# A change to a kernel

A Trainium2 kernel in raw Bass for eight cores. Each change is traced through the code before it is run; then its result is given, and at the end why.

## The inputs

The reference program's inputs, by name, type and shape, before any split over the cores:

~~~text
L0_attn_x: float32 [16, 2048, 1024]
L0_attn_conv_w: float32 [1024, 7]
L0_attn_norm1_w: float32 [1024]
L0_attn_norm2_w: float32 [1024]
L0_attn_Wdecay: float32 [1024, 1024]
L0_attn_bdecay: float32 [1024]
L0_attn_Wgate: float32 [1024, 1024]
L0_attn_bgate: float32 [1024]
L0_attn_state_scale: float32 []
L0_attn_Wk: float32 [1024, 256]
L0_attn_M: float32 [256, 256]
L0_attn_Wmem: float32 [256, 1024]
L0_attn_mem_scale: float32 []
L0_attn_Wc: float32 [3072, 1024]
L0_attn_bc: float32 [1024]
L0_attn_Wup: float32 [1024, 4096]
L0_attn_Wg: float32 [1024, 4096]
L0_attn_Wdown: float32 [4096, 1024]
L0_ffn_gate_W: float32 [1024, 8]
L0_ffn_W1: float32 [8, 1024, 512]
L0_ffn_b1: float32 [8, 512]
L0_ffn_W2: float32 [8, 512, 1024]
L0_ffn_b2: float32 [8, 1024]
L0_ffn_Ws1: float32 [1024, 512]
L0_ffn_bs1: float32 [512]
L0_ffn_Ws2: float32 [512, 1024]
L0_ffn_bs2: float32 [1024]
L0_ffn_route_scale: float32 []
~~~

## The kernel

This version passes the check below. Parts that the changes do not touch are left out, as marked.

~~~python
import numpy as np
from collections import Counter
from contextlib import ExitStack
import concourse.bass as bass
import concourse.mybir as mybir
from concourse.bass_utils import run_bass_kernel_spmd
F32 = mybir.dt.float32
BF16 = mybir.dt.bfloat16
I32 = mybir.dt.int32
AF = mybir.ActivationFunctionType
ALU = mybir.AluOpType
AX = mybir.AxisListType
P = 128
T = 2048
NSEQ = 2
D = 1024
DC = D // P
FT = 512
NF = T // FT
NTILE = T // P
TPF = FT // P
DM = 256
DF = 4096
E = 8
H = 512
HP = 8
NT = NSEQ * NTILE
NB = NSEQ * NF
FC = DF // P
NCH = 24
RING = 5
KB = 1024
TJ = NTILE * 2 + 7
NJ = NSEQ * TJ
TJ4 = (TJ + 3) // 4 * 4
SB0 = 16512
ROUTE_AT = 4
ROUTE_STEPS = 15
RANK_AT = ROUTE_AT + 3
TOK_AT = ROUTE_AT + ROUTE_STEPS
SUM_AT = TJ + 5
UNITS = [("zz", 0), ("zz", 1), ("zz", 2), ("k", 0), ("zz", 3), ("zz", 4), ("h2", 0), ("zz", 5), ("h2", 1),
         ("zz", 6), ("zz", 7)]
MIX = [(0, 0, 16), (1, 0, 10), (0, 16, 18), (1, 10, 18), (2, 0, 18), (3, 0, 9), (3, 9, 18)]
LOC_AT = {2: (0, 0), 3: (0, 2), 5: (1, 0), 6: (1, 2)}
NXG = 4
IN_TURN = [(tt, step) for tt in range(TPF) for step in range(5)]
SKEWED = sorted(IN_TURN, key=lambda p: (2 * p[0] + p[1], p[0]))
class Waits:
    def __init__(self, eng):
        self.eng = eng
        self.seen = {}
    def wait_ge(self, sem, value):
        if value > self.seen.get(sem.name, 0):
            self.eng.wait_ge(sem, value)
            self.seen[sem.name] = value
class Chain:
    def __init__(self, w, sem):
        self.w = w
        self.sem = sem
        self.n = 0
    def step(self, inst):
        self.n += 1
        inst.then_inc(self.sem, 1)
    def sync(self):
        if self.n:
            self.w.wait_ge(self.sem, self.n)
class Region:
    def __init__(self, nc, base):
        self.nc = nc
        self.at = base
    def take(self, name, shape, dt=F32):
        size = 2 if dt == BF16 else 4
        n = size * int(np.prod(shape[1:]))
        t = self.nc.alloc_sbuf_tensor_at(name, list(shape), dt, offset=self.at)
        self.at += (n + 31) // 32 * 32
        assert self.at <= 229344, (name, self.at)
        return t
def build():
    nc = bass.Bass("TRN2", target_bir_lowering=False)
    def din(name, shape, dt=F32):
        return nc.dram_tensor(name, list(shape), dt, kind="ExternalInput").ap()
    x_in = din("x", [NSEQ, T, D])
    y_out = nc.dram_tensor("y", [NSEQ, T, D], F32, kind="ExternalOutput").ap()
    Wdecay = din("Wdecay", [D, D]); Wgate = din("Wgate", [D, D])
    Wk = din("Wk", [D, DM]); M_i = din("M", [DM, DM]); Wmem = din("Wmem", [DM, D])
    Wc = din("Wc", [3 * D, D])
    Wg = din("Wg", [D, DF]); Wup = din("Wup", [D, DF]); Wdown = din("Wdown", [DF, D])
    W1 = din("W1", [E, D, H]); W2 = din("W2", [E, H, D])
    Ws1 = din("Ws1", [D, H]); Ws2 = din("Ws2", [H, D])
    gateW = din("gateW", [D, E])
    n1w_i = din("n1w_c", [P, DC]); n2w_i = din("n2w_c", [P, DC])
    bd_i = din("bd_c", [P, DC]); bg_i = din("bg_c", [P, DC])
    cw_i = din("cw_cols", [P, DC * 7])
    bc_i = din("bc_all", [P, D]); bs1_i = din("bs1_c", [P, 4])
    b1_i = din("b1z", [P, H]); b2_i = din("b2s", [E + 1, D])
    ss_i = din("ss", [P, 1]); ms_i = din("ms", [P, 1]); rs_i = din("rs", [P, 1])
    def scratch(name, shape, dt):
        return nc.dram_tensor(name, shape, dt, kind="Internal").ap()
    scr_w = scratch("scr_w", [NCH, P, 4096], BF16)
# ... lines 101 to 107 left out
    def const(name, a):
        return nc.inline_tensor(np.ascontiguousarray(a, dtype=np.float32), name).ap()
# ... lines 110 to 112 left out
    prow_i = const("prow_i", np.tile(np.arange(P) - P, (P, 1)))
    wrev_i = const("wrev_i", np.tile(np.arange(E, 0, -1), (P, 1)))
    mask_i = const("mask_i", np.tile(np.arange(E * NTILE) % NTILE > 0, (P, 1)))
    full_i = const("full_i", np.tile(np.arange(2 * NTILE) * P, (P, 1)))
    jrow_i = const("jrow_i", np.tile(np.arange(TJ4), (P, 1)))
    es = ExitStack()
    with es:
        def sem(name):
            return es.enter_context(nc.semaphore(name))
        keep = Region(nc, SB0)
        eye_f = keep.take("eye_f", [P, P])
        at_eye = keep.at
        eye_b = keep.take("eye_b", [P, P], BF16)
        eye_s = keep.take("eye_s", [P, 1, 32])
# ... lines 127 to 133 left out
        carA = keep.take("carA", [P, DC]); carC = keep.take("carC", [P, DC])
        at_st = keep.at
        S1c = keep.take("S1c", [P, NT]); R1c = keep.take("R1c", [P, NT])
        NMSc = keep.take("NMSc", [P, NT]); NMRc = keep.take("NMRc", [P, NT])
# ... lines 138 to 140 left out
        ve = keep.take("ve", [P, 2, TPF]); neghalf = keep.take("neghalf", [P, TPF])
        at_gt = keep.at
        tri = keep.take("tri", [P, P], BF16); ones_p = keep.take("ones_p", [P, P], BF16)
        gateW_b = keep.take("gateW_b", [P, DC, E], BF16)
# ... lines 145 to 148 left out
        GT = Region(nc, at_gt).take("GT", [E + 1, 8 * P], BF16)
        assert at_gt + 2 * KB <= keep.at
        TOK = [keep.take(f"TOK{s}", [P, TJ], I32) for s in range(NSEQ)]
        rt = Region(nc, at_st)
        DST = [rt.take(f"DST{s}", [P, TJ], I32) for s in range(NSEQ)]
        assert rt.at <= at_st + 4 * 4 * NT
        bs1c = keep.take("bs1c", [P, 4]); b2s = keep.take("b2s", [E + 1, D], BF16)
        b1z = keep.take("b1z", [P, H], BF16)
# ... lines 157 to 160 left out
        TE = [keep.take(f"TE{s}", [P, TJ4], I32) for s in range(NSEQ)]
        GF = [keep.take(f"GF{s}", [P, NTILE, E + 1], BF16) for s in range(NSEQ)]
        mvo = keep.take("mvo", [P, 2, 2]); ro = keep.take("ro", [P, 2, 1]); nmo = keep.take("nmo", [P, 2, 1])
        top = keep.at
        ab = Region(nc, top)
        WdV = ab.take("WdV", [P, DC, D], BF16); WgV = ab.take("WgV", [P, DC, D], BF16)
        at_wk = ab.at
        WkV = ab.take("WkV", [P, DC, DM], BF16)
        diags = ab.take("diags", [P, DC * 7, 32], BF16)
        ab.at = max(ab.at, top + 50 * KB)
        at_wc = ab.at
        Wc1V = ab.take("Wc1V", [P, DC, D], BF16); Wc2V = ab.take("Wc2V", [P, DC, D], BF16)
        at_y = ab.at
        YV = ab.take("YV", [P, 2, D], BF16)
        bcb = ab.take("bcb", [P, D])
        at_tmp = ab.at
        hT = ab.take("hT", [P, DC, HP + FT], BF16)
        dk = [ab.take(f"dk{i}", [P, 1 + FT]) for i in range(2)]
# ... lines 179 to 184 left out
        stT = ab.take("stT", [P, DC, FT], BF16)
        at_h2 = ab.at
        h2 = ab.take("h2", [P, TPF, D], BF16)
        h2Tst = ab.take("h2Tst", [P, DC, FT], BF16)
        XT = Region(nc, ab.at).take("XT", [P, DC, DM], BF16)
        hn = ab.take("hn", [P, TPF, D], BF16)
        at_xr = ab.at
        xr = ab.take("xr", [P, 8, D])
        WmV = ab.take("WmV", [P, 2, D], BF16); M_b = ab.take("M_b", [P, 2, DM], BF16)
        Wc3V = Region(nc, at_h2).take("Wc3V", [P, DC, D], BF16)
        rg = Region(nc, top)
        ring = [rg.take(f"ring{i}", [P, 4096], BF16) for i in range(RING)]
        h2Tin = [rg.take(f"h2Tin{i}", [P, DC, FT], BF16) for i in range(2)]
        assert h2Tin[1] is not None and top + 48 * KB <= at_wc
        at_g = rg.at
        gT = rg.take("gT", [P, FC, FT], BF16)
        at_z = rg.at
        zb = rg.take("zb", [P, TPF, D]); xb = rg.take("xb", [P, 2, D])
        at_s = rg.at
        slu = [rg.take(f"slu{i}", [P, FT]) for i in range(2)]
        xnr = rg.take("xnr", [P, TPF, D], BF16)
        xnT = rg.take("xnT", [P, DC, FT], BF16)
        at_b = rg.at
        xg = [rg.take(f"xg{i}", [P, D], BF16) for i in range(NXG)]
        at_c = rg.at
        Ws1V = rg.take("Ws1V", [P, DC, H], BF16)
        xs = [rg.take(f"xs{i}", [P, DC, FT], BF16) for i in range(2)]
        at_p = rg.at + 2 * KB
        page_at = [at_p + 8 * KB * i for i in range(4)]
        page_at += [top + 40 * KB, top + 48 * KB]
        page_at += [top + 8 * KB * i for i in (2, 3, 4, 0, 1)]
        page_at += [at_g + 16 * KB, at_g + 24 * KB] + [at_z + 8 * KB * i for i in range(3)]
        page = [Region(nc, a).take(f"page{i}", [P, E * H], BF16) for i, a in enumerate(page_at)]
        rt = Region(nc, at_g)
        hsT = [rt.take(f"hsT{i}", [P, 4, FT], BF16) for i in range(4)]
        rt = Region(nc, at_s)
        xgT = [rt.take(f"xgT{i}", [P, DC, P], BF16) for i in range(2)]
        yev = [rt.take(f"yev{i}", [P, D]) for i in range(2)]
        Ws2V = rt.take("Ws2V", [P, 4, D], BF16)
        assert rt.at <= at_b
        rt = Region(nc, at_c)
        yb1 = [rt.take(f"yb1_{i}", [P, D]) for i in range(3)]
        yb2 = [rt.take(f"yb2_{i}", [P, D]) for i in range(2)]
        at_hg = rt.at
        hg = rt.take("hg", [P, H], BF16)
        hgT = rt.take("hgT", [P, 4, P], BF16)
        x1b = rt.take("x1b", [P, D])
        assert rt.at <= at_p
        yb1L = [Region(nc, page_at[3 + i]).take(f"yb1L_{i}", [P, D]) for i in range(5)]
        yb2L = [Region(nc, page_at[3 + i] + 4 * KB).take(f"yb2L_{i}", [P, D]) for i in range(5)]
        Ws1L = Region(nc, page_at[2]).take("Ws1L", [P, DC, H], BF16)
        xsL = [Region(nc, page_at[i]).take(f"xsL{i}", [P, DC, FT], BF16) for i in range(2)]
        x1L = [Region(nc, at_c + 4 * KB * i).take(f"x1L_{i}", [P, D]) for i in range(5)]
        xsP = Region(nc, page_at[4]).take("xsP", [P, DC, FT], BF16)
        rt = Region(nc, at_c)
        sc = rt.take("sc", [P, NTILE, E]); oh1 = rt.take("oh1", [P, NTILE, E]); oh2 = rt.take("oh2", [P, NTILE, E])
        t1 = rt.take("t1", [P, NTILE, E]); t2 = rt.take("t2", [P, NTILE, E])
        m1 = rt.take("m1", [P, NTILE, 1]); m2 = rt.take("m2", [P, NTILE, 1]); mx = rt.take("mx", [P, NTILE, 1])
        picks = rt.take("picks", [P, E, NTILE], BF16)
        rk = rt.take("rk", [P, 2, E * NTILE]); cum = rt.take("cum", [P, E, NTILE]); base = rt.take("base", [P, E, NTILE])
        over = rt.take("over", [P, E, NTILE]); nt = rt.take("nt", [P, E, 1]); incl = rt.take("incl", [P, E, 1])
        past = rt.take("past", [P, TJ4, E]); tj = rt.take("tj", [P, TJ4])
        assert rt.at <= at_c + 8 * KB
        rt = Region(nc, at_c)
        onp = rt.take("onp", [P, 2 * NTILE, P], BF16)
# ... lines 250 to 253 left out
        dest = rt.take("dest", [P, TJ]); spare = rt.take("spare", [P, TJ]); held = rt.take("held", [P, TJ])
        assert rt.at <= at_hg
        pp = [es.enter_context(nc.psum_tensor(f"pp{i}", [P, 1024], F32)) for i in range(4)]
        def bank(b):
            return pp[b // 2][:, (b % 2) * FT:(b % 2 + 1) * FT]
        def bankb(b, half_):
            return bank(b).bitcast(BF16)[:, half_ * FT:(half_ + 1) * FT]
        pairs = (pp[2], pp[3])
        def half(ap, hh):
            return ap[:, hh * FT:(hh + 1) * FT]
        def rows(dram, G):
            return dram[G // NTILE, (G % NTILE) * P:(G % NTILE + 1) * P, :]
        def kcn(dram):
            return dram.rearrange("(c p) n -> p c n", p=P)
        def pen(dram):
            return dram.rearrange("e p n -> p e n")
# ... lines 270 to 272 left out
        N_EYE = 1 + 1 + 2 + 1 + 2 + 1
        N_SETUP = N_EYE + 1 + 1
# ... lines 275 to 292 left out
        gu_acc = sem("gu_acc"); silu_ready = sem("silu_ready"); ff_ready = sem("ff_ready")
        down_acc = sem("down_acc"); z_added = sem("z_added")
        mix_in = [sem(f"mix_in{i}") for i in range(TPF)]; xres_in = [sem(f"xres_in{i}") for i in range(2)]
        varz_ready = sem("varz_ready"); rz_ready = sem("rz_ready"); varx_ready = sem("varx_ready")
        x1_ready = sem("x1_ready"); rx_ready = sem("rx_ready"); xn_ready = sem("xn_ready")
        x1_out = [sem(f"x1_out{i}") for i in range(TPF)]
        xnrow_out = [sem(f"xnrow_out{i}") for i in range(TPF)]
        xnT_acc = sem("xnT_acc"); xnT_ready = sem("xnT_ready"); xnT_ready_dve = sem("xnT_ready_dve"); xnT_out = sem("xnT_out")
        logit_acc = sem("logit_acc"); lg_ready = sem("lg_ready"); score_ready = sem("score_ready")
        picks_ready = sem("picks_ready"); gf_ready = sem("gf_ready")
        rank_acc = sem("rank_acc"); rank_copied = sem("rank_copied"); slots_ready = sem("slots_ready")
        ones_ready = sem("ones_ready"); tok_acc = sem("tok_acc"); tok_ready = sem("tok_ready")
        cast_e = sem("cast_e")
        w1_in = sem("w1_in"); w2_in = sem("w2_in")
        ws1_in = sem("ws1_in"); ws2_in = sem("ws2_in"); xs_in = [sem(f"xs_in{i}") for i in range(NF)]
        sh1_acc = sem("sh1_acc"); hs_ready = sem("hs_ready"); sh2_acc = sem("sh2_acc")
        gt_acc = sem("gt_acc"); gt_ready = sem("gt_ready")
        xg_in = [sem(f"xg_in{i}") for i in range(NXG)]
        t1_acc = sem("t1_acc"); xgT_ready = sem("xgT_ready"); h_acc = sem("h_acc"); gelu_ready = sem("gelu_ready")
        t2_acc = sem("t2_acc"); hgT_ready = sem("hgT_ready"); y_acc = sem("y_acc"); y_copied = sem("y_copied")
        y_st = [sem(f"y_st{i}") for i in range(2)]
        yb_in = [sem(f"yb_in{i}") for i in range(3)]; ybL_in = [sem(f"ybL_in{i}") for i in range(5)]
        sum1_ready = sem("sum1_ready"); sum2_ready = sem("sum2_ready"); varo_ready = sem("varo_ready")
        ro_ready = sem("ro_ready"); normed_ready = sem("normed_ready")
        x1b_in = sem("x1b_in")
        out_ready = sem("out_ready"); out_ready_pool = sem("out_ready_pool")
        y_out_done = [sem(f"y_out_done{i}") for i in range(3)]; y_out_doneL = [sem(f"y_out_doneL{i}") for i in range(5)]
        def chunk_freed(w, n):
            b, r = n // NCH, n % NCH
            if r < 16:
                w.wait_ge(gu_acc, 2 * (FC * b + 4 * (r // 2) + 3) + 1 + r % 2)
            else:
                w.wait_ge(down_acc, 32 * b + 4 * (r - 16) + 4)
        def x1_landed(w):
            for i in range(TPF):
                w.wait_ge(x1_out[i], 16 * NB)
        def xnrows_landed(w, b):
            for i in range(TPF):
                w.wait_ge(xnrow_out[i], 16 * b)
        def by_dve(i):
            return i < NTILE or i % 4 == 3
        def added(w, i):
            n = sum(by_dve(k) == by_dve(i) for k in range(i + 1))
            w.wait_ge(out_ready if by_dve(i) else out_ready_pool, n)
        def x1_in(w, q):
            w.wait_ge(x_land[q % 5], 16 * (NT // 8 + q // 5 + 1))
        def sum_bufs(i):
            if i < NTILE:
                return yb1[i % 3], yb2[i % 2], yb_in[i % 3], 32 * (i // 3 + 1)
            q = i - NTILE
            return yb1L[q % 5], yb2L[q % 5], ybL_in[q % 5], 32 * (q // 5 + 1)
        def sum_pair(i):
            return pp[3] if i < NTILE or i % 2 == 0 else pp[2]
        def sync_program(sp):
            w = Waits(sp)
            def load_x(G):
                sp.dma_start(out=xr[:, G % 8], in_=rows(x_in, G)).then_inc(x_land[G % 8], 16)
            def store_h2T(F):
                w.wait_ge(h2T_ready, DC * (F + 1))
                sp.dma_start(out=scr_h2T[F], in_=h2Tst[:]).then_inc(h2T_out, 16)
            def load_h2T(b):
                w.wait_ge(h2T_out, 16 * (b + 1))
                if b >= 2:
                    w.wait_ge(gu_acc, 2 * FC * (b - 1))
                else:
                    w.wait_ge(conv_acc, 2 * NB)
                    w.wait_ge(k_acc, 2 * NB)
                if b == 1:
                    w.wait_ge(comb_acc, 2 * NT)
                sp.dma_start(out=h2Tin[b % 2][:], in_=scr_h2T[b]).then_inc(h2Tin_in[b % 2], 16)
            def load_chunk(n):
                if n < 4:
                    w.wait_ge(zz_acc, 2 * DC * NB)
                elif n < RING:
                    w.wait_ge(conv_acc, 2 * NB)
                    w.wait_ge(k_acc, 2 * NB)
                else:
                    chunk_freed(w, n - RING)
                w.wait_ge(cast_out, 16 * NCH)
                sp.dma_start(out=ring[n % RING][:], in_=scr_w[n % NCH]).then_inc(ring_in[n % RING], 16)
# ... lines 373 to 398 left out
            def load_page(i):
                w.wait_ge(cast_e, 16 * 18)
                sp.dma_start(out=page[i][:], in_=scr_e[i]).then_inc(w1_in if i < 8 else w2_in, 16)
            def load_xs(b, dst):
                w.wait_ge(xnT_out, 16 * (b + 1))
                sp.dma_start(out=dst, in_=scr_xnT[b]).then_inc(xs_in[b % NF], 16)
            def store_xnT(b):
                w.wait_ge(xnT_ready, DC * (b + 1) if b < NB - 1 else DC * b + 4)
                if b == NB - 1:
                    w.wait_ge(xnT_ready_dve, 4)
                sp.dma_start(out=scr_xnT[b], in_=xnT[:]).then_inc(xnT_out, 16)
# ... lines 410 to 440 left out
            for i in range(2):
                w.wait_ge(x1_out[i], 16 * NB)
            w.wait_ge(xn_ready, NT - 2)
            load_page(13)
            w.wait_ge(sh1_acc, 12)
            load_page(4)
            w.wait_ge(x1_ready, NT)
            load_page(15)
            x1_landed(w)
            w.wait_ge(xn_ready, NT)
            load_page(14)
            store_xnT(NB - 1)
            w.wait_ge(h_acc, RANK_AT)
            w.wait_ge(logit_acc, NB)
            w.wait_ge(xnT_out, 16 * NB)
            sp.dma_start(out=Ws2V[:], in_=scr_e[17].rearrange("p (c n) -> p c n", c=4)).then_inc(ws2_in, 16)
            def load_sum(i):
                s, t = i // NTILE, i % NTILE
                y1, y2, landed, _ = sum_bufs(i)
                last = (s + 1) * TJ
                for k in range(2):
                    w.wait_ge(y_st[k], 16 * ((last + 1 - k) // 2))
                if s == 0:
                    w.wait_ge(tok_ready, 2)
                    if i >= 3:
                        w.wait_ge(y_out_done[i % 3], 16 * (i // 3))
                    if i >= 2:
                        w.wait_ge(sum2_ready, i - 1)
                else:
                    w.wait_ge(h_acc, NJ)
                    if t >= 5:
                        w.wait_ge(y_out_doneL[t % 5], 16 * (t // 5))
                for k, y in enumerate((y1, y2)):
                    sp.dma_start(out=y[:], in_=scr_y[s][k * T + t * P:k * T + (t + 1) * P, :]).then_inc(landed, 16)
            def load_x1(i):
                if i < NTILE:
                    if i:
                        added(w, i - 1)
                    sp.dma_start(out=x1b[:], in_=rows(scr_x1, i)).then_inc(x1b_in, 16)
                else:
                    q = i - NTILE
                    if q >= 5:
                        added(w, i - 5)
                    sp.dma_start(out=x1L[q % 5][:], in_=rows(scr_x1, i)).then_inc(x_land[q % 5], 16)
            def store_out(i):
                added(w, i)
                done = y_out_done[i % 3] if i < NTILE else y_out_doneL[(i - NTILE) % 5]
                sp.dma_start(out=rows(y_out, i), in_=sum_bufs(i)[0][:]).then_inc(done, 16)
# ... lines 489 to 517 left out
        def gpsimd_program(pool):
# ... lines 519 to 536 left out
            def cast_chunk(r):
                if r < 16:
                    j, src = r // 2, (Wg, Wup)[r % 2]
                    out = scr_w[r].rearrange("p (c n) -> p c n", c=DC)
                    pool.dma_start(out=out, in_=kcn(src[:, j * FT:(j + 1) * FT])).then_inc(cast_out, 16)
                else:
                    dh, q = (r - 16) // 4, (r - 16) % 4
                    out = scr_w[r].rearrange("p (c n) -> p c n", c=DC)
                    pool.dma_start(out=out, in_=kcn(Wdown[q * 1024:(q + 1) * 1024, dh * FT:(dh + 1) * FT])
                                   ).then_inc(cast_out, 16)
            def halo(F):
                if F:
                    w.wait_ge(conv_acc, 2 * F)
                if F % NF:
                    w.wait_ge(hT_ready, DC * F)
                    pool.tensor_copy(hT[:, :, 0:HP], hT[:, :, FT:FT + HP]).then_inc(halo_ready, 1)
                else:
                    pool.memset(hT[:, :, 0:HP], 0.0).then_inc(halo_ready, 1)
            def block_rstd(F):
                s = slice(F * TPF, (F + 1) * TPF)
                w.wait_ge(var_ready, F + 1)
                own.step(pool.tensor_scalar_add(ve[:, 0], mv[:, :, 1], 1e-11))
                own.step(pool.tensor_scalar_add(ve[:, 1], mv[:, :, 1], 1e-5))
                own.sync()
                pool.tensor_tensor(S1c[:, s], ve[:, 0], neghalf[:], ALU.pow)
                pool.tensor_tensor(R1c[:, s], ve[:, 1], neghalf[:], ALU.pow).then_inc(rstd_ready, 1)
# ... lines 563 to 594 left out
            def gather_x(n):
                s = n // TJ
                w.wait_ge(tok_ready, s + 1)
                xnrows_landed(w, NF * (s + 1))
                if n >= NXG:
                    w.wait_ge(t1_acc, n - NXG + 1)
                pool.indirect_dma_start(
                    out=xg[n % NXG][:], out_offset=None, in_=scr_xn[s],
                    in_offset=bass.IndirectOffsetOnAxis(ap=TOK[s][:, n % TJ:n % TJ + 1], axis=0)
                ).then_inc(xg_in[n % NXG], 16)
            def after(b, tt, step):
                G = b * TPF + tt
# ... lines 607 to 624 left out
            for b in range(NB + 1):
# ... lines 626 to 630 left out
                for tt in range(TPF):
                    G = b * TPF + tt
                    if b:
                        w.wait_ge(x1_out[tt], 16 * b)
                    else:
                        w.wait_ge(h2_ready, NT)
                        for i in range(4):
                            w.wait_ge(mix_out[i], 16 * NB)
                    pool.dma_start(out=zb[:, tt], in_=rows(scr_mix, G)).then_inc(mix_in[tt], 16)
                    if tt < 2:
                        pool.dma_start(out=xb[:, tt], in_=rows(x_in, G)).then_inc(xres_in[tt], 16)
                if 1 <= b <= 5:
                    for i in range(6 + 2 * b, 8 + 2 * b):
                        cast_page(i)
                if b == NB - 1:
                    for n in range(NXG):
                        gather_x(n)
            last_row = pool.to_reg(2 * T - 1)
            def scatter_y(n):
                s = n // TJ
                w.wait_ge(y_copied, 2 * (n + 1))
                pool.indirect_dma_start(
                    out=scr_y[s], out_offset=bass.IndirectOffsetOnAxis(ap=DST[s][:, n % TJ:n % TJ + 1], axis=0),
                    in_=yev[n % 2][:], in_offset=None, bounds_check=last_row, oob_is_err=False).then_inc(y_st[n % 2], 16)
            def sum_scale(i):
                sl = i % 2
                w.wait_ge(varo_ready, i + 1)
                own.step(pool.tensor_scalar_add(ro[:, sl], mvo[:, sl, 1:2], 1e-5))
                own.sync()
                own.step(pool.tensor_tensor(ro[:, sl], ro[:, sl], neghalf[:, 0:1], ALU.pow))
                own.step(pool.tensor_scalar_mul(nmo[:, sl], mvo[:, sl, 0:1], -1.0))
                own.sync()
                pool.tensor_tensor(nmo[:, sl], nmo[:, sl], ro[:, sl], ALU.mult).then_inc(ro_ready, 1)
            def add_x1(i):
                q = i - NTILE
                y1 = sum_bufs(i)[0]
                w.wait_ge(normed_ready, i + 1)
                x1_in(w, q)
                pool.tensor_tensor(y1[:], y1[:], x1L[q % 5][:], ALU.add).then_inc(out_ready_pool, 1)
            for n in range(NJ):
                if n >= 2:
                    scatter_y(n - 2)
                if n + NXG < NJ:
                    gather_x(n + NXG)
# ... lines 675 to 683 left out
        def tensor_program(pe):
            w = Waits(pe)
            def turn_rows(src, b0, p):
                for ci in range(2):
                    for tt in range(TPF):
                        c = 2 * p + ci
                        i = pe.transpose(bankb(b0, ci)[:, tt * P:(tt + 1) * P], src[:, tt, c * P:(c + 1) * P],
                                         eye_b[:])
                return i
            def turn_x(F):
                w.wait_ge(hn_ready, TPF * (F + 1))
                for p in range(4):
                    b0 = (2, 3, 0, 1)[p]
                    if F >= 1:
                        w.wait_ge(sig_ready, 2 * DC * F)
                    if F == 1:
                        w.wait_ge(Y_ready, 4)
                    turn_rows(hn, b0, p).then_inc(xT_acc, 1)
            def turn_h2(F, q, b0s):
                w.wait_ge(h2_ready, TPF * (F + 1))
                for k, b0 in enumerate(b0s):
                    turn_rows(h2, b0, 2 * q + k).then_inc(h2T_acc, 1)
            def pair_emptied(F, u):
                if u < 0:
                    return
                kind, c = UNITS[u]
                if kind == "zz":
                    w.wait_ge(sig_ready, 2 * (F * DC + c) + 2)
                elif kind == "k":
                    w.wait_ge(kT_ready, 2 * (F + 1))
                elif F:
                    w.wait_ge(h2T_ready, DC * (F - 1) + 4 * c + 4)
                else:
                    pair_emptied(F, u - 2)
# ... lines 718 to 733 left out
            def mix(F, tt, k0, k1):
                G = F * TPF + tt
# ... lines 736 to 741 left out
                for kc in range(k0, k1):
# ... lines 743 to 749 left out
                    for hh in range(2):
                        i = pe.matmul(half(pt, hh), lhs, half(rhs, hh), start=(kc == 0), stop=(kc == 17))
                        if kc == 17:
                            i.then_inc(comb_acc, 1)
# ... lines 754 to 809 left out
            def turn_xn(b):
                w.wait_ge(xn_ready, TPF * (b + 1))
                w.wait_ge(z_added, 8 * (b + 1))
                for p in range(4):
                    turn_rows(xnr, 4 + p, p).then_inc(xnT_acc, 1)
            def logits(b):
                w.wait_ge(gateW_in, 16)
                if b < NB - 1:
                    w.wait_ge(xnT_ready, DC * (b + 1))
                else:
                    w.wait_ge(xnT_ready, DC * b + 4)
                    w.wait_ge(xnT_ready_dve, 4)
                for tt in range(TPF):
                    for kc in range(DC):
                        i = pe.matmul(bank(7)[:, tt * E:(tt + 1) * E], xnT[:, kc, tt * P:(tt + 1) * P],
                                      gateW_b[:, kc, :], start=(kc == 0), stop=(kc == DC - 1))
                i.then_inc(logit_acc, 1)
            def rank(s, b0):
                w.wait_ge(picks_ready, s + 1)
                w.wait_ge(route_in, 64)
                for k, tab in enumerate((tri, ones_p)):
                    i = pe.matmul(bank(b0)[:, k * P:(k + 1) * P], tab[:], picks[:].rearrange("p e t -> p (e t)"),
                                  start=True, stop=True)
                i.then_inc(rank_acc, 1)
            def fill_slots(s, b0):
                w.wait_ge(ones_ready, s + 1)
                for kt in range(2 * NTILE):
                    i = pe.matmul(bank(b0)[:, 0:3 * TJ], onp[:, kt], ont[:, kt].rearrange("p a j -> p (a j)"),
                                  start=(kt == 0), stop=(kt == 2 * NTILE - 1))
                i.then_inc(tok_acc, 1)
            w.wait_ge(h2T_ready, DC * (NB - 1))
            for b in range(NB):
# ... lines 842 to 845 left out
                for fc in range(FC):
                    N = b * FC + fc
# ... lines 848 to 888 left out
            def free(value):
                pe.free_register(pe.get_value_cache().lookup(value).val)
            raw = [pe.alloc_register(f"ex{i}") for i in range(4)]
            expert = {}
            def shared_in(b, wv, src, hcs=range(4)):
                w.wait_ge(ws1_in, 16 if b < NF else 32)
                w.wait_ge(xs_in[b % NF], 16 * (b // NF + 1))
                w.wait_ge(ff_ready, FC * NB)
                for hc in hcs:
                    if 4 * b + hc >= 2:
                        w.wait_ge(hs_ready, 4 * b + hc - 1)
                    for kc in range(DC):
                        i = pe.matmul(bank(2 + hc % 2), wv[:, kc, hc * P:(hc + 1) * P], src[:, kc, :],
                                      start=(kc == 0), stop=(kc == DC - 1))
                    i.then_inc(sh1_acc, 1)
            def turn_gates(s, h):
                w.wait_ge(gf_ready, s + 1)
                w.wait_ge(hs_ready, 4 * NF if s == 0 else 4 * (NF + 2 * h + 1))
                for t in range(8):
                    i = pe.transpose(bank(2).bitcast(BF16)[0:E + 1, t * P:(t + 1) * P], GF[s][:, 8 * h + t, :], eye_b[:])
                i.then_inc(gt_acc, 1)
            def shared_out(i):
# ... lines 911 to 917 left out
                elif i == NTILE + 1:
                    w.wait_ge(y_copied, 2 * NJ)
                elif i > 0:
                    w.wait_ge(sum1_ready, 2 * i)
                for hh in range(2):
                    pe.matmul(half(pt, hh), GT[:, t * P:(t + 1) * P], half(b2s, hh), start=True, stop=False)
                    for hc in range(4):
                        j = pe.matmul(half(pt, hh), hsT[b % NF][:, hc, tt * P:(tt + 1) * P], half(Ws2V[:, hc], hh),
                                      start=False, stop=(hc == 3))
                    j.then_inc(sh2_acc, 1)
            def turn_in(n):
                w.wait_ge(xg_in[n % NXG], 16 * (n // NXG + 1))
                if n >= 1:
                    w.wait_ge(xgT_ready, n)
                for c in range(DC):
                    i = pe.transpose(bank(0).bitcast(BF16)[:, c * P:(c + 1) * P], xg[n % NXG][:, c * P:(c + 1) * P], eye_b[:])
                i.then_inc(t1_acc, 1)
            def hidden(n):
# ... lines 936 to 944 left out
                if n == 0:
                    w.wait_ge(w1_in, 16 * 8)
                pe.matmul(bank(1), eye_b[:, bass.ds(v, 1)].to_broadcast([P, P]), b1z[:], start=True, stop=False)
                free(v * 2 + at_eye)
                for kc in range(DC):
                    i = pe.matmul(bank(1), xgT[n % 2][:, kc, :], page[kc][:, bass.ds(v * H, H)],
                                  start=False, stop=(kc == DC - 1))
                    free(v * H * 2 + page_at[kc])
                i.then_inc(h_acc, 1)
            def turn_hidden(n):
                w.wait_ge(gelu_ready, n + 1)
                if n >= 1:
                    w.wait_ge(hgT_ready, n)
                else:
                    w.wait_ge(hs_ready, 4 * NF)
                for hc in range(4):
                    i = pe.transpose(bankb(3, 0)[:, hc * P:(hc + 1) * P], hg[:, hc * P:(hc + 1) * P], eye_b[:])
                i.then_inc(t2_acc, 1)
            def expert_out(n):
                v = expert.pop(n)
                w.wait_ge(hgT_ready, n + 1)
                if n >= 1:
                    w.wait_ge(y_copied, 2 * n)
                if n == 0:
                    w.wait_ge(w2_in, 16 * 8)
                    w.wait_ge(xnT_ready, DC * (NB - 1) + 4)
                for hh in range(2):
                    for hc in range(4):
                        i = pe.matmul(half(pp[2], hh), hgT[:, hc, :], page[8 + 2 * hc + hh][:, bass.ds(v * FT, FT)],
                                      start=(hc == 0), stop=(hc == 3))
                        free(v * FT * 2 + page_at[8 + 2 * hc + hh])
# ... lines 976 to 1019 left out
        def vector_program(v):
# ... lines 1021 to 1036 left out
            own.sync()
            v.tensor_tensor(diags[:], *bass.broadcast_tensor_aps(eye_s[:], cw_c[:].rearrange("p (n o) -> p n o", o=1)),
                            ALU.mult).then_inc(dve_setup, 1)
            def row_stats(G):
                tt = G % TPF
                w.wait_ge(x_land[G % 8], 16 * (G // 8 + 1))
                for hh in range(2):
                    own.step(v.bn_stats(bns[:, tt, hh], half(xr[:, G % 8], hh)))
                own.sync()
                if tt == 0 and G:
# ... lines 1047 to 1052 left out
            def block_stats(F):
                s = slice(F * TPF, (F + 1) * TPF)
                w.wait_ge(rstd_ready, F + 1)
                own.step(v.tensor_scalar_mul(S1c[:, s], S1c[:, s], float((1 + 1e-6) ** -0.5)))
                own.step(v.scalar_tensor_tensor(NMRc[:, s], mv[:, :, 0], -1.0, R1c[:, s], ALU.mult, ALU.mult))
                own.sync()
                v.scalar_tensor_tensor(NMSc[:, s], mv[:, :, 0], -1.0, S1c[:, s],
                                       ALU.mult, ALU.mult).then_inc(stats_ready, 1)
            def decay(F, c):
                N = F * DC + c
# ... lines 1063 to 1083 left out
            for F in range(NB):
# ... lines 1085 to 1093 left out
                for tt in range(TPF):
                    G = F * TPF + tt
# ... lines 1096 to 1102 left out
                    for hh in range(2):
                        w.wait_ge(comb_acc, 2 * G + hh + 1)
                        v.scalar_tensor_tensor(half(xr[:, G % 8], hh), half(pairs[tt % 2], hh), NMRc[:, G:G + 1],
                                               half(xr[:, G % 8], hh), ALU.add, ALU.add).then_inc(mixed_ready, 1)
                    if tt == 0 and F + 1 < NB:
                        for k in range(2, TPF):
# ... lines 1109 to 1111 left out
            def finish(b, tt, step):
                G = b * TPF + tt
                seq, g = G // NTILE, G % NTILE
                own.sync()
                if step == 0:
                    w.wait_ge(z_added, 8 * (b + 1))
                    for hh in range(2):
                        own.step(v.bn_stats(bns[:, tt, hh], half(zb[:, tt], hh)))
                    own.sync()
                    v.bn_aggr(mvz[:, tt], bns[:, tt]).then_inc(varz_ready, 1)
# ... lines 1122 to 1128 left out
                elif step == 3:
                    w.wait_ge(x1_ready, G + 1)
                    for hh in range(2):
                        own.step(v.bn_stats(bns[:, tt, hh], half(zb[:, tt], hh)))
                    own.sync()
                    v.bn_aggr(mvx[:, tt], bns[:, tt]).then_inc(varx_ready, 1)
# ... lines 1135 to 1142 left out
            def take_logits(b):
                w.wait_ge(logit_acc, b + 1)
                if b == NF:
                    w.wait_ge(score_ready, 1)
                k = b % NF * TPF
                v.tensor_copy(lg[:, k:k + TPF, :].rearrange("p t e -> p (t e)"),
                              bank(7)[:, 0:TPF * E]).then_inc(lg_ready, 1)
            def spread(a, b_):
                return bass.broadcast_tensor_aps(a, b_)
            def first_best(out, score, best):
                own.sync()
                own.step(v.reduce_max(best[:, :, 0], score[:], axis=AX.X))
                own.sync()
                own.step(v.tensor_tensor(t2[:], *spread(score[:], best[:]), ALU.is_ge))
                own.sync()
                own.step(v.tensor_tensor(t2[:], *spread(t2[:], wrev[:]), ALU.mult))
                own.sync()
                own.step(v.reduce_max(mx[:, :, 0], t2[:], axis=AX.X))
                own.sync()
                own.step(v.tensor_tensor(out[:], *spread(t2[:], mx[:]), ALU.is_ge))
            def slot_of(k, out, oh):
                own.sync()
                own.step(v.tensor_mul(t1[:], oh[:], base[:].rearrange("p e t -> p t e")))
                own.sync()
                own.step(v.reduce_sum(slf[:, k, :, 0], t1[:], axis=AX.X))
                own.sync()
                own.step(v.tensor_copy(out[:], slf[:, k, :, 0]))
# ... lines 1170 to 1265 left out
            for b in range(NB):
                for fc in range(FC):
                    N = b * FC + fc
# ... lines 1269 to 1278 left out
                for dh in range(2):
                    for tt in range(TPF):
                        w.wait_ge(mix_in[tt], 16 * (b + 1))
                        w.wait_ge(down_acc, 32 * b + 16 * dh + 12 + tt + 1)
                        v.tensor_add(half(zb[:, tt], dh), half(zb[:, tt], dh), bank(4 + tt)).then_inc(z_added, 1)
                    if b == NF and dh == 0:
                        for k in range(4, 7):
# ... lines 1286 to 1291 left out
            def take_in(n):
                w.wait_ge(t1_acc, n + 1)
                if n >= 2:
                    w.wait_ge(h_acc, n - 1)
                v.tensor_copy(xgT[n % 2][:].rearrange("p c n -> p (c n)"), bank(0).bitcast(BF16)).then_inc(xgT_ready, 1)
            def summed(i, step):
                s, t, sl = i // NTILE, i % NTILE, i % 2
                y1, y2, landed, count = sum_bufs(i)
                if step == 0:
                    w.wait_ge(landed, count)
                    for hh in range(2):
                        w.wait_ge(sh2_acc, 2 * i + hh + 1)
                        v.scalar_tensor_tensor(half(y1, hh), half(y1, hh), G1[s][:, t], half(sum_pair(i), hh),
                                               ALU.mult, ALU.add).then_inc(sum1_ready, 1)
                    w.wait_ge(sum1_ready, 2 * (i + 1))
# ... lines 1307 to 1317 left out
                else:
                    w.wait_ge(sum2_ready, i + 1)
                    for hh in range(2):
                        own.step(v.bn_stats(bns[:, sl, hh], half(y1, hh)))
                    own.sync()
                    if i >= 2:
# ... lines 1324 to 1350 left out
        def scalar_program(s):
# ... lines 1352 to 1354 left out
            def normed(F):
                for tt in range(TPF):
                    G = F * TPF + tt
                    w.wait_ge(stats_ready, F + 1)
                    if F > 0:
                        w.wait_ge(xT_acc, 4 * F)
                    s.activation(hn[:, tt], xr[:, G % 8], AF.Identity, bias=NMSc[:, G:G + 1],
                                 scale=S1c[:, G:G + 1]).then_inc(hn_ready, 1)
            def take_x(F):
                for c in range(DC):
                    w.wait_ge(xT_acc, 4 * F + c // 2 + 1)
                    w.wait_ge(halo_ready, F + 1)
                    if F > 0:
                        w.wait_ge(scan_ready, DC * F)
                    s.activation(hT[:, c, HP:], bankb((2, 3, 0, 1)[c // 2], c % 2), AF.Identity,
                                 scale=n1w[:, c:c + 1]).then_inc(hT_ready, 1)
            def take_h2(F, q, b0s):
                w.wait_ge(dve_setup, N_SETUP)
                for c in range(4 * q, 4 * q + 4):
                    w.wait_ge(h2T_acc, 4 * F + c // 2 + 1)
                    if F > 0:
                        w.wait_ge(h2T_out, 16 * F)
                    s.activation(h2Tst[:, c], bankb(b0s[c // 2 % 2], c % 2), AF.Identity,
                                 scale=n2w[:, c:c + 1]).then_inc(h2T_ready, 1)
            def scaled_state(F, c):
                N = F * DC + c
                w.wait_ge(scan_ready, N + 1)
                if F > 0:
                    w.wait_ge(comb_acc, 2 * TPF * F)
                s.activation(stT[:, c], st_f[c % 2][:], AF.Identity, scale=sscol[:]).then_inc(st_ready, 1)
            def squared(G):
                for hh in range(2):
                    w.wait_ge(mixed_ready, 2 * G + hh + 1)
                F, tt = G // TPF, G % TPF
                if F > 0:
                    w.wait_ge(h2T_acc, 4 * F)
                elif tt == 0:
                    w.wait_ge(Y_acc, 4)
                s.activation(h2[:, tt], xr[:, G % 8], AF.Square, accum_out=SQc[:, G:G + 1]).then_inc(sq_ready, 1)
            def normed2(G):
                w.wait_ge(r2_ready, G + 1)
                s.activation(h2[:, G % TPF], xr[:, G % 8], AF.Identity, scale=R2c[:, G:G + 1]).then_inc(h2_ready, 1)
# ... lines 1397 to 1401 left out
            for F in range(NB):
                for u, (kind, c) in enumerate(UNITS):
                    b0 = 2 * (u % 2)
                    if kind == "zz":
                        N = F * DC + c
# ... lines 1407 to 1415 left out
                        if c in LOC_AT:
                            q, r0 = LOC_AT[c]
                            w.wait_ge(conv_acc, 2 * F + q + 1)
                            for r in (r0, r0 + 1):
                                s.copy(locT[:, 4 * q + r], bank(4 + r)).then_inc(loc_ready, 1)
                        if c >= 2:
                            scaled_state(F, c - 2)
                    elif kind == "k":
                        for j in range(2):
                            w.wait_ge(k_acc, 2 * F + j + 1)
                            s.copy(kT[:, j], bank(b0 + j)).then_inc(kT_ready, 1)
                    elif F:
                        take_h2(F - 1, c, (b0, b0 + 1))
                scaled_state(F, 6)
                if F == 0:
                    for p in range(4):
                        w.wait_ge(XT_acc, p + 1)
                        s.copy(XT[:, 2 * p:2 * p + 2, :].rearrange("p a b -> p (a b)"),
                               bank((2, 3, 0, 1)[p])).then_inc(XT_ready, 1)
                    for p in range(4):
                        w.wait_ge(Y_acc, p + 1)
                        s.activation(half(YV[:, p // 2], p % 2), bank(4 + p), AF.Identity,
                                     scale=mscol[:]).then_inc(Y_ready, 1)
                scaled_state(F, 7)
                G = F * TPF
# ... lines 1441 to 1453 left out
            def take_xn(b, c):
                w.wait_ge(xnT_acc, 4 * b + c // 2 + 1)
                if b:
                    w.wait_ge(xnT_out, 16 * b)
                s.copy(xnT[:, c], bankb(4 + c // 2, c % 2)).then_inc(xnT_ready, 1)
            def scores(q):
                w.wait_ge(lg_ready, NF * (q + 1))
                if q:
                    w.wait_ge(tok_ready, 1)
                    w.wait_ge(sh1_acc, 4 * NF)
                s.activation(sc[:], lg[:], AF.Sigmoid).then_inc(score_ready, 1)
            for b in range(NB):
                for fc in range(FC):
                    N = b * FC + fc
                    w.wait_ge(gu_acc, 2 * N + 1)
                    if N >= 2:
                        w.wait_ge(ff_ready, N - 1)
                    s.activation(slu[fc % 2][:], bank(2 * (fc % 2)), AF.Silu).then_inc(silu_ready, 1)
                    if b == 0 and fc == 5:
                        take_h2(NB - 1, 0, (4, 5))
                        take_h2(NB - 1, 1, (6, 7))
                    if b and 22 <= fc < 30:
                        take_xn(b - 1, fc - 22)
                if b == NF:
                    scores(0)
            def take_shared(b, hcs=range(4)):
                for hc in hcs:
                    w.wait_ge(sh1_acc, 4 * b + hc + 1)
                    s.activation(hsT[b % NF][:, hc, :], bank(2 + hc % 2), AF.Gelu,
                                 bias=bs1c[:, hc:hc + 1]).then_inc(hs_ready, 1)
            def take_gates(q, h):
                w.wait_ge(gt_acc, 2 * q + h + 1)
                if 2 * q + h:
                    w.wait_ge(sh2_acc, 16 * (2 * q + h))
                s.copy(GT[:], bank(2).bitcast(BF16)[0:E + 1, :]).then_inc(gt_ready, 1)
            def take_y(n):
                if n >= 2:
                    w.wait_ge(y_st[n % 2], 16 * (n // 2))
                if n == 0:
                    xnrows_landed(w, NB)
                for hh in range(2):
                    w.wait_ge(y_acc, 2 * n + hh + 1)
                    s.copy(half(yev[n % 2], hh), half(pp[2], hh)).then_inc(y_copied, 1)
            def take_hidden(n):
                w.wait_ge(t2_acc, n + 1)
                if n >= 1:
                    w.wait_ge(y_acc, 2 * n)
                s.copy(hgT[:].rearrange("p c n -> p (c n)"), bankb(3, 0)).then_inc(hgT_ready, 1)
            def applied(i):
                sl = i % 2
                w.wait_ge(ro_ready, i + 1)
                w.wait_ge(sum2_ready, i + 1)
                y1 = sum_bufs(i)[0]
                s.activation(y1[:], y1[:], AF.Identity, bias=nmo[:, sl], scale=ro[:, sl]).then_inc(normed_ready, 1)
            for b in range(NF):
                take_shared(b)
            for n in range(NJ):
                if n >= 1:
                    take_hidden(n - 1)
                if n >= 2:
                    take_y(n - 2)
                w.wait_ge(h_acc, n + 1)
                w.wait_ge(t2_acc, n)
# ... lines 1517 to 1548 left out
            def _(eng):
                sync_program(eng)
            @block.gpsimd
            def _(eng):
                gpsimd_program(eng)
            @block.tensor
            def _(eng):
                tensor_program(eng)
            @block.vector
            def _(eng):
                vector_program(eng)
            @block.scalar
            def _(eng):
                scalar_program(eng)
    return nc
_nc_cache = None
def kernel(**inputs):
    global _nc_cache
    f32 = np.float32
    def cont(a):
        return np.ascontiguousarray(a, dtype=f32)
# ... lines 1570 to 1572 left out
    aux = {
# ... lines 1574 to 1592 left out
        "bc_all": cont(np.tile(inputs["L0_attn_bc"].reshape(1, D), (P, 1))),
# ... lines 1594 to 1596 left out
        "ss": cont(np.tile(np.reshape(inputs["L0_attn_state_scale"], (1, 1)), (P, 1))),
        "ms": cont(np.tile(np.reshape(inputs["L0_attn_mem_scale"], (1, 1)), (P, 1))),
        "rs": cont(np.tile(np.reshape(inputs["L0_ffn_route_scale"], (1, 1)), (P, 1))),
    }
    if _nc_cache is None:
        _nc_cache = build()
    nc = _nc_cache
# ... lines 1604 to 1611 left out
~~~

## The check

Each version is built for the chip and then run in the instruction-level simulator with its race detector on. The run must end, and the outputs must be finite and agree with the reference within bounds. A version can fail by a data race, a semaphore race, a deadlock, NaN or inf, wrong values, a read of memory that it has not written, or a refusal by the build. The simulator fills memory that was never written with NaN and refuses most reads of bytes that still belong to an earlier tile.

## Change 1, to the kernel above

~~~diff
--- before.py
+++ after.py
@@ -33,7 +33,9 @@
 TJ = NTILE * 2 + 7
 NJ = NSEQ * TJ
 TJ4 = (TJ + 3) // 4 * 4
-SB0 = 16512
+RING_SW = 8192
+SB0 = RING_SW + 128
+NYE = 4
 ROUTE_AT = 4
 ROUTE_STEPS = 15
 RANK_AT = ROUTE_AT + 3
@@ -77,7 +79,7 @@
         assert self.at <= 229344, (name, self.at)
         return t
 def build():
-    nc = bass.Bass("TRN2", target_bir_lowering=False)
+    nc = bass.Bass("TRN2", target_bir_lowering=False, dynamic_dma_scratch_size=RING_SW)
     def din(name, shape, dt=F32):
         return nc.dram_tensor(name, list(shape), dt, kind="ExternalInput").ap()
     x_in = din("x", [NSEQ, T, D])
@@ -204,6 +206,7 @@
         slu = [rg.take(f"slu{i}", [P, FT]) for i in range(2)]
         xnr = rg.take("xnr", [P, TPF, D], BF16)
         xnT = rg.take("xnT", [P, DC, FT], BF16)
+        rg.at += 8 * KB
         at_b = rg.at
         xg = [rg.take(f"xg{i}", [P, D], BF16) for i in range(NXG)]
         at_c = rg.at
@@ -219,7 +222,7 @@
         hsT = [rt.take(f"hsT{i}", [P, 4, FT], BF16) for i in range(4)]
         rt = Region(nc, at_s)
         xgT = [rt.take(f"xgT{i}", [P, DC, P], BF16) for i in range(2)]
-        yev = [rt.take(f"yev{i}", [P, D]) for i in range(2)]
+        yev = [rt.take(f"yev{i}", [P, D]) for i in range(NYE)]
         Ws2V = rt.take("Ws2V", [P, 4, D], BF16)
         assert rt.at <= at_b
         rt = Region(nc, at_c)
@@ -310,7 +313,7 @@
         xg_in = [sem(f"xg_in{i}") for i in range(NXG)]
         t1_acc = sem("t1_acc"); xgT_ready = sem("xgT_ready"); h_acc = sem("h_acc"); gelu_ready = sem("gelu_ready")
         t2_acc = sem("t2_acc"); hgT_ready = sem("hgT_ready"); y_acc = sem("y_acc"); y_copied = sem("y_copied")
-        y_st = [sem(f"y_st{i}") for i in range(2)]
+        y_st = [sem(f"y_st{i}") for i in range(NYE)]
         yb_in = [sem(f"yb_in{i}") for i in range(3)]; ybL_in = [sem(f"ybL_in{i}") for i in range(5)]
         sum1_ready = sem("sum1_ready"); sum2_ready = sem("sum2_ready"); varo_ready = sem("varo_ready")
         ro_ready = sem("ro_ready"); normed_ready = sem("normed_ready")
@@ -458,8 +461,8 @@
                 s, t = i // NTILE, i % NTILE
                 y1, y2, landed, _ = sum_bufs(i)
                 last = (s + 1) * TJ
-                for k in range(2):
-                    w.wait_ge(y_st[k], 16 * ((last + 1 - k) // 2))
+                for k in range(NYE):
+                    w.wait_ge(y_st[k], 16 * ((last + NYE - 1 - k) // NYE))
                 if s == 0:
                     w.wait_ge(tok_ready, 2)
                     if i >= 3:
@@ -651,7 +654,7 @@
                 w.wait_ge(y_copied, 2 * (n + 1))
                 pool.indirect_dma_start(
                     out=scr_y[s], out_offset=bass.IndirectOffsetOnAxis(ap=DST[s][:, n % TJ:n % TJ + 1], axis=0),
-                    in_=yev[n % 2][:], in_offset=None, bounds_check=last_row, oob_is_err=False).then_inc(y_st[n % 2], 16)
+                    in_=yev[n % NYE][:], in_offset=None, bounds_check=last_row, oob_is_err=False).then_inc(y_st[n % NYE], 16)
             def sum_scale(i):
                 sl = i % 2
                 w.wait_ge(varo_ready, i + 1)
@@ -1487,13 +1490,13 @@
                     w.wait_ge(sh2_acc, 16 * (2 * q + h))
                 s.copy(GT[:], bank(2).bitcast(BF16)[0:E + 1, :]).then_inc(gt_ready, 1)
             def take_y(n):
-                if n >= 2:
-                    w.wait_ge(y_st[n % 2], 16 * (n // 2))
+                if n >= NYE:
+                    w.wait_ge(y_st[n % NYE], 16 * (n // NYE))
                 if n == 0:
                     xnrows_landed(w, NB)
                 for hh in range(2):
                     w.wait_ge(y_acc, 2 * n + hh + 1)
-                    s.copy(half(yev[n % 2], hh), half(pp[2], hh)).then_inc(y_copied, 1)
+                    s.copy(half(yev[n % NYE], hh), half(pp[2], hh)).then_inc(y_copied, 1)
             def take_hidden(n):
                 w.wait_ge(t2_acc, n + 1)
                 if n >= 1:
~~~

### Trace

1. The hunks in order.
   - `RING_SW = 8192`, `SB0 = RING_SW + 128`, `NYE = 4`: the first tile moves from 16512 to 8320, so every `keep`, `ab` and `rg` address drops by 8192.
   - `bass.Bass(..., dynamic_dma_scratch_size=RING_SW)`: the software descriptor scratch is set to 8192 bytes.
   - `rg.at += 8 * KB` after `xnT`: a gap of 8 KiB before `at_b`.
   - `yev`: four tiles of 4 KiB where there were two; `Ws2V` moves up behind them.
   - `y_st`: four semaphores.
   - `load_sum`: waits on all `NYE` semaphores with new counts.
   - `scatter_y` and `take_y`: slot and semaphore indexed by `n % NYE`.

2. Space. Before, `SB0` was 16384 + 128; now it is 8192 + 128, which matches the declared scratch. From `top`, `rg` holds ring 40 KiB, `h2Tin` 16 KiB, `gT` 32 KiB, `zb` and `xb` 24 KiB, so `at_s` is `top` + 112 KiB. Then `slu` 4, `xnr` 8, `xnT` 8 and gap 8 put `at_b` at `top` + 140 KiB. With `top` 8 KiB lower, `at_b` and everything after it, the pages included, keep their absolute addresses. The overlay from `at_s` is `xgT` 4, `yev` 16, `Ws2V` 8: 28 KiB, or 28672 bytes, exactly `at_b - at_s`. `assert rt.at <= at_b` holds with equality.

3. Is the smaller scratch enough? A `cast_chunk` covers 128 x 8 runs of 512 elements, 1024 runs over 16 engines, about 64 per engine and side. A row load or a gather has 128 rows. The Trainium skill warns of too many descriptors for the carveout, but does not state how a reduced one is divided. No overflow can be read from the printed lines.

4. Scatter counts. TJ = 39, NJ = 78. `take_y` at n = 0 to 3 has no slot wait. At n = 4 it waits `y_st[0] >= 16`, which scatter 0 supplies. At n = 41 it waits `y_st[1] >= 160`: scatters 1, 5, ..., 37 are ten, correct. At n = 77 it waits `y_st[1] >= 304`: nineteen scatters, 1 to 73, correct. A scatter n follows `y_copied >= 2 * (n + 1)`, and its copy already waited for the previous scatter of that slot, so two DMAs never share a semaphore in flight. That closes the semaphore race.

5. `load_sum`, s = 0, last = 39: (42 - k) // 4 gives 10, 10, 10, 9. Indices 0..38 modulo 4 number 10, 10, 10, 9. For s = 1, last = 78: 81, 80, 79, 78 over 4 give 20, 20, 19, 19, and 0..77 gives the same. Every scatter is covered.

6. The shift of `xg`, `Ws1V`, `xs` and pages 0..3 against the `ab` tiles: they now lie 8 KiB further from `top`, facing other early tiles than before. Part of the `ab` list (tiles between `dk` and `stT`) and most early load waits are left out, so the exact overlaps cannot be formed. `Ws2V`, now in the gap, is loaded after `logit_acc >= NB` and `xnT_out >= 16 * NB`, long after the mixer.

7. What do the four `yev` tiles cover? Offsets from `at_s`: `slu` 0..4 KiB, `xnr` 4..12, `xnT` 12..20. `yev[0]` is 4..8, `yev[1]` 8..12, `yev[2]` 12..16, `yev[3]` 16..20. The first two cover `xnr`, as before. The last two cover `xnT`, which only `Ws2V` covered before.

8. Is the first write of `yev[2]` ordered after the last reads of `xnT`? The readers for block 7 are PE's `logits(7)` and the DMA of `store_xnT(NB - 1)`: `sp.dma_start(out=scr_xnT[b], in_=xnT[:]).then_inc(xnT_out, 16)`. The old tenant `Ws2V` had `w.wait_ge(logit_acc, NB)` and `w.wait_ge(xnT_out, 16 * NB)` in front of its load.

   `take_y(2)` has n < NYE, so no `y_st` wait, and n is not 0. It waits only `y_acc >= 5`, then copies into `yev[2]`. The wait at n = 0, `xnrows_landed(w, NB)`, is on `xnrow_out`, the stores of `xnr`, not on `xnT_out`.

9. Can another semaphore bring `xnT_out = 128` to ACT in time? ACT's own `take_xn(b, c)` waits `16 * b`, at most 112 for block 7. PE's `expert_out(0)` waits `w2_in >= 128` and `xnT_ready >= 60`. The last is only ACT's own production of half the tile. Pages counted in `w2_in` end with page 14, whose load SP issues before `store_xnT(NB - 1)`, so `w2_in` proves nothing about the store.

   After issuing the store, SP first meets `w.wait_ge(h_acc, RANK_AT)`, with RANK_AT = 7, and only then `xnT_out`. ACT reaches `take_y(2)` in its trip n = 4, having waited `h_acc` only up to 4. So neither `Ws2V` and `ws2_in`, nor any later SP load, can carry the completion back to that copy without `h_acc` having reached 7. Nothing in the printed lines makes ACT hold that copy until then.

10. Could DMA order save it? The store starts once `xnT_ready >= 60` and `xnT_ready_dve >= 4` hold. Starting, or being issued on SP, is not having read the data. The DMA skill page gives a kernel author the full completion increment as the ordering for landed data; no such wait stands before the ACT write. SP may also sit at `load_page(14)`'s waits while ACT proceeds.

11. `take_y(3)` at trip n = 5 repeats it for 16..20 KiB of the overlay, chunks 4..7 of `xnT`, with `y_acc >= 7` alone. Whether `logits(7)` precedes `expert_out(2)` on PE lies in left-out lines (976 to 1019). If it does, `y_acc` orders the PE read; it does not order the DMA read, which no PE wait shown covers. ACT's remaining loop lines (1517 to 1548) are left out too, and no order is guessed from them.

12. `scatter_y` itself: up to four scatters may be in flight where two were. They read different slots, and scatters to `scr_y` were already unordered in pairs. Reuse of a slot is closed by step 4.

13. Weighing. Addresses, counts and slot reuse close. The open place is `yev[2]` and `yev[3]` on the bytes of `xnT`: ACT writes them with no wait on `xnT_out >= 16 * NB`, while the store of block 7 may still read. This would damage `scr_xnT[7]`, but a race detector should report the unordered pair first, whatever values result. The left-out lines leave a small chance of an order not visible here. The forecast is a data race.

Verdict before the run: it fails with a data race (chance of passing: 13 in 100).

### Result

The version failed with a data race.

~~~text
RaceCondition: Single-core race (core 0)
WRITE(yev2_179) without proper synchronization with prior op READ(xnT_147) that updates xnT_out to 128, but this WRITE only waited on xnT_out >= 112. The prior op is SDMA packets on HWDGE queue of SP (qSPDynamicHW) engines 0,1,2,3,4,5,6,7,8,9,10,11,12,13,14,15 (#316 on engine 0).
Prior Instruction I-872 :  SP DMACopy out=[dt.bfloat16@scr_xnT_set+3670016:[[4096, 128], [1, 4096]]] in=[dt.bfloat16@xnT_147_set:[[4096, 128], [1, 4096]]] queue=qSPDynamicHW mode=Copy oob_is_err=True cce_op=AluOpType.bypass single_packet=False ant_dge_precooked=True  update:S[xnT_out]+=16
Current Instruction I-26865 : ACT TensorCopy out=[dt.float32@yev2_179_set:[[1024, 128], [1, 512]]] in=[dt.float32@pp2_set:[[1024, 128], [1, 512]]]  update:S[y_copied]++1
  F
~~~

## Trying a fix

Steps 7 to 9 found it: ACT's WRITE to `yev2` waited only on `xnT_out` >= 112, while SP's READ of `xnT` brings 128. Placing `yev[2]` and `yev[3]` in the added gap, and `Ws2V` with its existing waits on `xnT`, removes the overlap without another ACT wait.

~~~diff
--- before.py
+++ after.py
@@ -223,6 +223,7 @@
         rt = Region(nc, at_s)
         xgT = [rt.take(f"xgT{i}", [P, DC, P], BF16) for i in range(2)]
-        yev = [rt.take(f"yev{i}", [P, D]) for i in range(NYE)]
+        yev = [rt.take(f"yev{i}", [P, D]) for i in range(2)]
         Ws2V = rt.take("Ws2V", [P, 4, D], BF16)
+        yev += [rt.take(f"yev{i}", [P, D]) for i in range(2, NYE)]
         assert rt.at <= at_b
         rt = Region(nc, at_c)
~~~

From `at_s`, `Ws2V` takes 12..20 KiB, exactly `xnT`, behind its waits on `logit_acc` and `xnT_out`. The new slots take 20..28 KiB, the gap, so the total still meets `at_b`. Only mixer tiles held those bytes earlier, and `y_acc` probably comes after their last uses. The printed `y_st` counts close. What remains is a `y_st` wait in left-out lines, or a late fault that this race hid; both look unlikely. Chance of passing: 88 in 100.

The patched version passed the check.

The run confirms that the new layout removes the reported overlap and that no later fault stops the check; the patched version was not run on a chip. The patch cures the fault and gives up nothing: four slots, the smaller scratch and the gap stay. The forecast's order against the earlier mixer tiles, and its doubt about other `y_st` waits, were guesses at left-out lines. No hunk was tested alone.

## Why change 1 failed

A tile laid over an older one needs its first write ordered after every earlier access to those bytes; for a DMA read the full completion count gives that order. In the kernel before the change, `take_y` with its two `yev` tiles wrote only over `xnr`, whose stores `xnrows_landed(w, NB)` covers. Only `Ws2V` lay on `xnT`, and its load waits for `logit_acc` at `NB` and `xnT_out` at `16 * NB`.

On a chip the copy could corrupt the stored `scr_xnT[7]`. How often is not run. By the code no wait orders the pair, and the Trainium skill's DMA page offers the completion semaphore as the ordering.

The trace in hindsight. The forecast was right. Step 8 decided it, with steps 7 and 9.

Step 2 is false in "the pages included, keep their absolute addresses": only `page_at[0]` to `page_at[3]` do. The other twelve of sixteen hang on `top`, `at_g` or `at_z` and drop 8192 bytes. Step 1 errs the other way: "every `keep`, `ab` and `rg` address drops by 8192" is false for the `rg` tiles from `at_b` on, which the 8 KiB gap holds in place.

Step 10 is false in "SP may also sit at `load_page(14)`'s waits while ACT proceeds": `expert_out(0)` needs `w2_in` at 128, eight loads with page 14 among them, so `take_y(2)` cannot come before that load lands. The race needs only the later store.

Steps 6 and 11 named left-out lines and guessed nothing. The patched version keeps the smaller scratch and the shifted buffers, which closes steps 3 and 6 for the simulator only. `yev[3]` is not in the message; the patch moves it too.

To carry over. When a list of overlaid buffers grows, lay out in bytes which older tile each new entry covers, and check that its first write is ordered after that tile's last reads and writes, the DMA reads included, by its own wait or through another engine's; first trips skip the slot-reuse wait.
